# A change to a kernel

A Trainium2 kernel in raw Bass. Each change is traced through the code before it is run; then its result is given, and at the end why.

## The inputs

From the reference program:

~~~python
kernel_name = 'mk_flamingo_gated_d1_seqx_r8_e5e71d'
~~~

The reference program's inputs, by name, type and shape:

~~~text
x: float32 [32, 128, 128]
ctx_2048: float32 [32, 128, 256]
mask_BxS2_fk1: float32 [32, 128]
g_xattn: float32 [1]
g_ffn: float32 [1]
L0_xattn_W_src: float32 [256, 256]
L0_xattn_b_src: float32 [256]
L0_xattn_W_tgt: float32 [128, 128]
L0_xattn_b_tgt: float32 [128]
L0_xattn_W_out: float32 [128, 256]
L0_xattn_b_out: float32 [128]
L0_ffn_router_w: float32 [8, 128]
L0_ffn_w1: float32 [8, 128, 512]
L0_ffn_w2: float32 [8, 512, 128]
~~~

## The kernel

This version passes the check below. Parts that the changes do not touch are left out, as marked.

~~~python
from contextlib import ExitStack
import concourse.bass as bass
from concourse import mybir
F32 = mybir.dt.float32
BF16 = mybir.dt.bfloat16
U32 = mybir.dt.uint32
I32 = mybir.dt.int32
F32R = mybir.dt.float32r
ALU = mybir.AluOpType
ACT = mybir.ActivationFunctionType
AX = mybir.AxisListType
BATCH = 32
T = 128
D = 128
SRC = 256
FCH = SRC // 128
HEADS = 8
HD = D // HEADS
HALF = HEADS // 2
VPAD = 32
EXPERTS = 8
HID = 512
HCH = HID // 128
GROUP = 4
GROUPS = BATCH // GROUP
EPS = 1e-5
SCALE = float(HD) ** -0.5
MASKED = 1e30
LAG_PROJ = 4
LAG_SCORE = 6
LAG_PV = 7
LAG_O = 8
LAG_OUT = 3
LAG_ROUTE = 4
LAG_SEND = 5
STEADY = LAG_SEND
DRAINED = GROUPS + LAG_SEND + 1
ROW = D + 2
CAP = BATCH * T
REGION = CAP + 128
PICKS = 2 * BATCH * T
RING = 8
XRING = 4
LAG_UP = 2
LAG_HT = 3
LAG_DOWN = 4
SLOTS = -(-(PICKS // 128 + EXPERTS - 1) // RING) * RING
SPARE = SLOTS - PICKS // 128
NOWHERE = 1 << 20
W1_STEPS = range(GROUP, GROUP + EXPERTS)
def each_step(eng, body):
    for g in range(STEADY):
        for k in range(GROUP):
            body(g, k)
    with eng.Fori(STEADY, GROUPS) as g:
        for k in range(GROUP):
            body(g, k)
    for g in range(GROUPS, DRAINED):
        for k in range(GROUP):
            body(g, k)
def sequence(g, k, lag):
    n = GROUP * g + (k - lag)
    if isinstance(n, int) and not 0 <= n < BATCH:
        return None
    return n
def group(g, lag):
    n = g - lag
    if isinstance(n, int) and not 0 <= n < GROUPS:
        return None
    return n
def each_slot(eng, body):
    for r in range(RING):
        body(0, r)
    with eng.Fori(1, SLOTS // RING) as q:
        for r in range(RING):
            body(q, r)
    for r in range(LAG_DOWN):
        body(SLOTS // RING, r)
def slot_of(q, r, lag):
    j = RING * q + (r - lag)
    if isinstance(j, int) and not 0 <= j < SLOTS:
        return None
    return j
def wait(eng, sem, value):
    if not isinstance(value, int) or value > 0:
        eng.wait_ge(sem, value)
def gated_cross_attention_moe(nc, x, ctxT, mask, g_xattn, g_ffn, w_srcT, b_src, w_tgtT, b_tgt,
                              w_outT, b_out, routerT, w1, w2, ident_c, headmask_c, iota_c, dest_c, strict_c,
                              below_c, padmeta_c, rows, picked, out):
    with ExitStack() as stack:
        def sb(name, shape, dt=F32):
            return stack.enter_context(nc.sbuf_tensor(name, shape, dt))
        def bank(name, cols=512):
            return stack.enter_context(nc.psum_tensor(name, [128, cols], F32))
        def sem(name):
            return stack.enter_context(nc.semaphore(name))
        ident = sb("ident", [128, 128])
        headmask = sb("headmask", [128, HEADS])
        iota = sb("iota", [128, SLOTS + EXPERTS])
        iota8 = iota[:, 0:EXPERTS]
        dest = sb("dest", [128, BATCH, 2], I32)
        strict = sb("strict", [128, 128])
        strict_b = sb("strict_b", [128, 128], BF16)
        ones_b = sb("ones_b", [128, 128], BF16)
        below = sb("below", [128, EXPERTS, EXPERTS])
        padrow = sb("padrow", [128, ROW])
        regions = sb("regions", [128, EXPERTS])
        wsrc = sb("wsrc", [128, FCH, SRC])
        wtgt = sb("wtgt", [128, D])
        wout = sb("wout", [128, 2, D])
        wout_g = sb("wout_g", [128, 2, D])
        bkey = sb("bkey", [128, 1])
        bqry = sb("bqry", [128, 1])
        bval = sb("bval", [128, D])
        bout = sb("bout", [128, D])
        bout_g = sb("bout_g", [128, D])
        gates = sb("gates", [128, 2])
        tgates = sb("tgates", [128, 2])
        router = sb("router", [128, 128])
        w1s = sb("w1s", [128, EXPERTS, HID])
        w2s = sb("w2s", [128, EXPERTS, HCH, D])
        maskbc = sb("maskbc", [128, BATCH * T])
        maskrow = sb("maskrow", [1, BATCH * T])
        penalty = sb("penalty", [128, BATCH * T], BF16)
# ... lines 125 to 129 left out
        ctxs = sb("ctxs", [128, GROUP, FCH, T])
        xn = sb("xn", [128, GROUP, D])
        xnT = sb("xnT", [128, 2, T])
        kT = sb("kT", [128, 2, T])
        qT = sb("qT", [128, 2, T])
# ... lines 135 to 140 left out
        rsum = sb("rsum", [128, 2, HEADS])
        on = sb("on", [128, GROUP, D])
# ... lines 143 to 169 left out
        before = sb("before", [128, EXPERTS], BF16)
# ... lines 171 to 177 left out
        more = sb("more", [128, EXPERTS, BATCH])
        nslots = sb("nslots", [128, EXPERTS])
        upto = sb("upto", [128, EXPERTS, EXPERTS])
        ends = sb("ends", [128, EXPERTS])
        past = sb("past", [128, SLOTS, EXPERTS])
# ... lines 183 to 186 left out
        slot_row = sb("slot_row", [128, SLOTS], I32)
        slot_exp = sb("slot_exp", [128, SLOTS], I32)
        prow = sb("prow", [128, EXPERTS])
        pad_row = sb("pad_row", [128, EXPERTS], I32)
# ... lines 191 to 202 left out
        ps_proj = bank("ps_proj")
# ... lines 204 to 207 left out
        s_const = sem("s_const")
        s_ffnw = sem("s_ffnw")
        s_x = sem("s_x")
        s_ctx = [sem(f"s_ctx{i}") for i in range(GROUP)]
        s_zero = sem("s_zero")
        s_pool0 = sem("s_pool0")
        s_gate = sem("s_gate")
        s_setup = sem("s_setup")
        s_st1 = sem("s_st1")
# ... lines 217 to 226 left out
        s_v = sem("s_v")
# ... lines 228 to 258 left out
        s_pads = sem("s_pads")
        s_total = sem("s_total")
        s_plan = sem("s_plan")
# ... lines 262 to 279 left out
        ROUTE = 23
        STATS = 2 * GROUP
        POS = 5
        SEND = 16 * 2 * GROUP
        PLAN = 16
        x_v = x.rearrange("b t d -> t b d")
        out_v = out.rearrange("b t d -> t b d")
        picked_v = picked.rearrange("(b t k) d -> t b k d", t=T, k=2)
        mask_v = mask.rearrange("b t -> (b t)").unsqueeze(0)
        small = ((ident[:, :], ident_c), (headmask[:, :], headmask_c), (wtgt[:, :], w_tgtT),
                 (wsrc[:, :, :], w_srcT.rearrange("(c p) o -> p c o", p=128)),
                 (bkey[:, :], b_src[0:D].unsqueeze(1)),
                 (bqry[:, :], b_tgt.unsqueeze(1)),
                 (bval[:, :], b_src[D:2 * D].unsqueeze(0).broadcast_to([128, D])),
                 (bout[:, :], b_out.unsqueeze(0).broadcast_to([128, D])),
                 (gates[:, 0:1], g_xattn.unsqueeze(0).broadcast_to([128, 1])),
                 (gates[:, 1:2], g_ffn.unsqueeze(0).broadcast_to([128, 1])),
                 (wout[:, :, :], w_outT.rearrange("(c p) o -> p c o", p=128)),
                 (router[:, :], routerT),
                 (iota[:, :], iota_c),
                 (dest[:, :, :], dest_c),
                 (strict[:, :], strict_c),
                 (below[:, :, :], below_c),
                 (padrow[:, D:ROW].bitcast(I32), padmeta_c),
                 (maskrow[:, :], mask_v),
                 (maskbc[:, :], mask_v.broadcast_to([128, BATCH * T])))
        ALL_CONST = 16 * len(small)
        def flat(ap):
            return ap.rearrange("p a b -> p (a b)")
        def heads(ap):
            return ap.rearrange("p (h s) -> p h s", h=HALF)
        def seqs(ap):
            return ap.rearrange("p (b s) -> p b s", b=GROUP)
        block = stack.enter_context(nc.Block())
        @block.sync
        def _(sp):
            sp.dma_start(xs[:, 0:GROUP, :], x_v[:, 0:GROUP, :]).then_inc(s_x, 16)
            for dst, src in small:
                sp.dma_start(dst, src).then_inc(s_const, 16)
            for b in range(GROUP):
                sp.dma_start(ctxs[:, b, :, :], ctxT[:, b, :, :]).then_inc(s_ctx[b], 16)
            sp.dma_start(w1s[:, :, :], w1.rearrange("e d h -> d e h")).then_inc(s_ffnw, 16)
            sp.wait_ge(s_setup, 4)
            for i in range(SPARE):
                at = EXPERTS * REGION + 128 * i
                sp.dma_start(rows[at:at + 128, :], padrow[:, :]).then_inc(s_pads, 16)
            with sp.Fori(1, GROUPS) as g:
                sp.wait_ge(s_x, 16 * g)
                sp.dma_start(xs[:, bass.ds(GROUP * g, GROUP), :],
                             x_v[:, bass.ds(GROUP * g, GROUP), :]).then_inc(s_x, 16)
                for b in range(GROUP):
                    sp.wait_ge(s_proj, GROUP * g + (b - GROUP + 1))
                    sp.dma_start(ctxs[:, b, :, :],
                                 ctxT[:, bass.ds(GROUP * g + b, 1), :, :]
                                 .rearrange("p o c t -> p (o c) t")).then_inc(s_ctx[b], 16)
            for e in range(EXPERTS):
                sp.dma_start(w2s[:, e, :, :], w2[e, :, :].rearrange("(c p) d -> p c d", p=128)
                             ).then_inc(s_ffnw, 16)
            sp.wait_ge(s_plan, PLAN)
            sp.wait_ge(s_pads, 16 * SPARE)
            for e in range(EXPERTS):
                r = sp.value_load(pad_row[0:1, e:e + 1], min_val=0, max_val=EXPERTS * REGION - 128)
                sp.dma_start(rows[bass.ds(r, 128), :], padrow[:, :]).then_inc(s_pads, 16)
            sp.wait_ge(s_pads, 16 * (SPARE + EXPERTS))
            sp.wait_ge(s_send, SEND * GROUPS)
            def load(j, r, first):
                at = sp.value_load(slot_row[0:1, j:j + 1] if isinstance(j, int)
                                   else slot_row[0:1, bass.ds(j, 1)],
                                   min_val=0, max_val=(EXPERTS + 1) * REGION - 128)
                if not first:
                    sp.wait_ge(f_send[r], 2 * (j - r))
                sp.dma_start(xg[:, r, :], rows[bass.ds(at, 128), :]).then_inc(f_load[r], 16)
            for r in range(RING):
                load(r, r, True)
            with sp.Fori(1, SLOTS // RING) as q:
                for r in range(RING):
                    load(RING * q + r, r, False)
            for r in range(RING):
                sp.wait_ge(f_send[r], 16 * (SLOTS // RING))
            for j in range(2):
                sp.dma_start(yb[:, j, :, :, :], picked_v[:, GROUP * j:GROUP * (j + 1), :, :]
                             ).then_inc(s_yb[j], 16)
            with sp.Fori(1, GROUPS // 2) as q:
                for j in range(2):
                    G = 2 * q + j
                    sp.wait_ge(s_y2, G - 1)
                    sp.dma_start(yb[:, j, :, :, :], picked_v[:, bass.ds(GROUP * G, GROUP), :, :]
                                 ).then_inc(s_yb[j], 16)
            sp.wait_ge(s_out, 16 * GROUPS)
        @block.gpsimd
        def _(pool):
# ... lines 371 to 377 left out
            def step(g, k):
                G = group(g, 0)
                if k == 1 and G is not None:
                    pool.wait_ge(s_ln1, G + 1)
                    wait(pool, s_xn, GROUP * G)
                    nc.gpsimd.tensor_tensor(rs1[:, :], ve1[:, :], minus_half[:, :],
                                            ALU.pow).then_inc(s_rs1, 1)
                G = group(g, LAG_OUT)
                if k == 2 and G is not None:
                    pool.wait_ge(s_ln2, G + 1)
                    wait(pool, s_x2n, GROUP * G)
                    nc.gpsimd.tensor_tensor(rs2[:, :], ve2[:, :], minus_half[:, :],
                                            ALU.pow).then_inc(s_rs2, 1)
                G = group(g, LAG_SEND)
                if k in (0, 1) and G is not None:
                    pool.wait_ge(s_pos, POS * G + 4)
                    pool.wait_ge(s_rt, ROUTE * G + ROUTE)
                    pool.wait_ge(s_xr, 2 * G + 2)
                    settled()
                    for b in range(GROUP):
                        nc.gpsimd.indirect_dma_start(
                            out=rows, out_offset=bass.IndirectOffsetOnAxis(ap=posi[:, k, b:b + 1], axis=0),
                            in_=xr[:, k, b, :], in_offset=None).then_inc(s_send, 16)
                n = sequence(g, k, LAG_PROJ)
                if n is not None:
                    r = (k - LAG_PROJ) % 2
                    pool.wait_ge(s_k, n + 1)
                    wait(pool, s_sc, 2 * (n - 1))
                    nc.gpsimd.tensor_tensor(
                        kblk[:, r, :, :], kT[:, r, :].unsqueeze(1).broadcast_to([128, HEADS, T]),
                        headmask[:, :].unsqueeze(2).broadcast_to([128, HEADS, T]),
                        ALU.mult).then_inc(s_kb, 1)
                G = group(g, 0)
                if k == 3 and G is not None:
                    pool.wait_ge(s_xn, GROUP * G + GROUP)
                    nc.gpsimd.tensor_tensor(
                        xs[:, bass.ds(GROUP * G, GROUP), :], xs[:, bass.ds(GROUP * G, GROUP), :],
                        bout_g[:, :].unsqueeze(1).broadcast_to([128, GROUP, D]),
                        ALU.add).then_inc(s_xb, 1)
            pool.wait_ge(s_setup, 4)
            bound = pool.to_reg(PICKS - 1)
            carriers = []
            def settled():
                carriers.append(None)
                c = len(carriers) % 32
                return nc.gpsimd.tensor_tensor(pscratch[0:1, c:c + 1], minus_half[0:1, 0:1],
                                               minus_half[0:1, 0:1], ALU.add)
            each_step(pool, step)
            def send(j, r):
                pool.wait_ge(f_y, j + 1)
                wait(pool, f_settled, j)
                settled().then_inc(f_settled, 1)
                nc.gpsimd.indirect_dma_start(
                    out=picked, out_offset=bass.IndirectOffsetOnAxis(
                        ap=xg[:, r, D + 1:D + 2].bitcast(I32), axis=0),
                    in_=yo[:, r, :], in_offset=None, bounds_check=bound,
                    oob_is_err=False).then_inc(f_send[r], 16)
# ... lines 435 to 440 left out
        def _(act):
            act.wait_ge(s_const, ALL_CONST)
            nc.scalar.activation(tgates[:, :], gates[:, :], ACT.Tanh).then_inc(s_gate, 1)
            def step(g, k):
                G = group(g, LAG_ROUTE)
                if k == 2 and G is not None:
                    wait(act, s_send, SEND * G)
                    for i in range(2):
                        nc.scalar.activation(xr[:, i, :, 0:D], x2n[:, :, :], ACT.Copy).then_inc(s_xr, 1)
                n = sequence(g, k, LAG_PROJ)
                if n is not None:
                    act.wait_ge(s_xT, n + 1)
                    wait(act, s_proj, n - 1)
                    nc.scalar.activation(xnT[:, (k - LAG_PROJ) % 2, :], ps_xT[:, 0:T],
                                         ACT.Copy).then_inc(s_xnT, 1)
                G = group(g, LAG_OUT)
                if k == 0 and G is not None:
                    act.wait_ge(s_onTp, G + 1)
                    wait(act, s_oproj, G)
                    nc.scalar.activation(flat(onT[:, :, :]), ps_tail[:, :], ACT.Copy).then_inc(s_onT, 1)
                if k == 3 and G is not None:
                    act.wait_ge(s_x2Tp, G + 1)
                    wait(act, s_lg, G)
                    nc.scalar.activation(flat(x2nT[:, :, :]), ps_tail[:, :],
                                         ACT.Copy).then_inc(s_x2nT, 1)
                n = sequence(g, k, LAG_PV)
                if n is not None:
                    r = (k - LAG_PV) % 2
                    wait(act, s_pv, n - 1)
                    for h in range(2):
                        act.wait_ge(s_pT, 2 * n + (h + 1))
                        nc.scalar.activation(flat(probT[:, r, HALF * h:HALF * (h + 1), :]),
                                             ps_pT[h][:, :], ACT.Copy).then_inc(s_pTs, 1)
                n = sequence(g, k, LAG_SCORE)
                if n is not None:
                    r = (k - LAG_SCORE) % 2
                    for h in range(2):
                        act.wait_ge(s_cen, 2 * n + (h + 1))
                        p = flat(prob[:, r, HALF * h:HALF * (h + 1), :])
                        nc.scalar.activation(p, p, ACT.Exp, scale=SCALE).then_inc(s_exp, 1)
                G = group(g, LAG_ROUTE)
                if k == 2 and G is not None:
                    act.wait_ge(s_rt, ROUTE * G + 2)
                    nc.scalar.activation(flat(lexp[:, :, :]), flat(lcen[:, :, :]),
                                         ACT.Exp).then_inc(s_lexp, 1)
                if isinstance(g, int) and GROUP * g + k in W1_STEPS:
                    e = GROUP * g + k - W1_STEPS[0]
                    act.wait_ge(s_ffnw, 16)
                    nc.scalar.activation(w1h[:, e, :], w1s[:, e, :], ACT.Copy).then_inc(s_w1h, 1)
                n = sequence(g, k, LAG_PV)
                if n is not None:
                    act.wait_ge(s_pv, n + 1)
                    wait(act, s_o, n)
                    nc.scalar.activation(flat(oT[:, :, :]), ps_o[:, 0:2 * T], ACT.Copy).then_inc(s_oT, 1)
# ... lines 495 to 510 left out
            for G in range(GROUPS):
                act.wait_ge(s_y2, G + 1)
                act.dma_start(out_v[:, GROUP * G:GROUP * (G + 1), :],
                              xs[:, GROUP * G:GROUP * (G + 1), :]).then_inc(s_out, 16)
        @block.vector
        def _(dve):
            dve.wait_ge(s_const, ALL_CONST)
            dve.wait_ge(s_zero, 4)
            nc.vector.tensor_scalar(penalty[0:1, :], maskrow[:, :], -1.0, MASKED,
                                    ALU.add, ALU.mult).then_inc(s_setup, 1)
            dve.wait_ge(s_gate, 1)
            nc.vector.tensor_scalar(flat(wout_g[:, :, :]), flat(wout[:, :, :]), tgates[:, 0:1], None,
                                    ALU.mult).then_inc(s_setup, 1)
            nc.vector.tensor_scalar(bout_g[:, :], bout[:, :], tgates[:, 0:1], None,
                                    ALU.mult).then_inc(s_setup, 1)
            nc.vector.memset(before[:, :], 0.0)
            nc.vector.memset(ones_b[:, :], 1.0)
            nc.vector.memset(padrow[:, 0:D], 0.0)
            nc.vector.tensor_copy(strict_b[:, :], strict[:, :])
            nc.vector.tensor_scalar(regions[:, :], iota8, float(REGION), None, ALU.mult)
            dve.wait_ge(s_setup, 3)
            nc.vector.memset(rsum[:, :, :], 1.0).then_inc(s_setup, 1)
            dve.wait_ge(s_setup, 4)
            carriers = []
            def settled():
                carriers.append(None)
                c = len(carriers) % 32
                nc.vector.memset(scratch[:, c:c + 1], 0.0)
            def statistics(G, s, st, mv, ve, nm, done, used):
# ... lines 540 to 548 left out
                dve.wait_ge(s, STATS * G + STATS)
                nc.vector.tensor_scalar(nm[:, :], mv[:, :, 0], -1.0, None, ALU.mult).then_inc(done[0], 1)
                nc.vector.tensor_scalar(ve[:, :], mv[:, :, 1], EPS, None, ALU.add).then_inc(done[1], 1)
            def normalise(G, seqs_of, dst, nm, rs, done):
                for b in seqs_of:
                    nc.vector.tensor_scalar(
                        dst[:, b, :], xs[:, bass.ds(GROUP * G + b, 1), :].rearrange("p o d -> p (o d)"),
                        nm[:, b:b + 1], rs[:, b:b + 1], ALU.add, ALU.mult).then_inc(done, 1)
            def route(G):
                at = [0]
                def then(ins):
                    at[0] += 1
                    ins.then_inc(s_rt, 1)
                def done(back=0):
                    dve.wait_ge(s_rt, ROUTE * G + (at[0] - back))
                logits = seqs(ps_tail[:, :])[:, :, 0:EXPERTS]
                def per_expert(ap):
                    return ap.unsqueeze(2).broadcast_to([128, GROUP, EXPERTS])
# ... lines 567 to 630 left out
            def plan():
                at = [0]
                def then(ins):
                    at[0] += 1
                    ins.then_inc(s_plan, 1)
                    dve.wait_ge(s_plan, at[0])
# ... lines 637 to 645 left out
                then(nc.vector.tensor_tensor(
                    upto[:, :, :], below[:, :, :],
# ... lines 648 to 664 left out
            def step(g, k):
                G = group(g, LAG_SEND)
                if k == 0 and G is not None:
                    position(G)
                G = group(g, LAG_OUT)
# ... lines 670 to 675 left out
                G = group(g, 0)
# ... lines 677 to 698 left out
                if n is not None:
# ... lines 700 to 706 left out
                    nc.vector.tensor_tensor(
                        on[:, (k - LAG_O) % GROUP, :].rearrange("p (h c) -> p h c", c=HD),
                        o3[:, :, 0:HD], rsum[:, r, :].unsqueeze(2).broadcast_to([128, HEADS, HD]),
                        ALU.mult).then_inc(s_on, 1)
                n = sequence(g, k, LAG_PROJ)
                if n is not None:
                    r = (k - LAG_PROJ) % 2
                    cols = bass.ds(n * T, T)
                    dve.wait_ge(s_proj, n + 1)
                    wait(dve, s_kb, n - 1)
                    nc.vector.scalar_tensor_tensor(kT[:, r, :], ps_proj[:, 0:T], bkey[:, :],
                                                   maskbc[:, cols], ALU.add, ALU.mult).then_inc(s_k, 1)
                    wait(dve, s_sc, 2 * (n - 1))
                    nc.vector.scalar_tensor_tensor(qT[:, r, :], ps_proj[:, T:2 * T], bqry[:, :],
                                                   maskbc[:, cols], ALU.add, ALU.mult).then_inc(s_q, 1)
                    wait(dve, s_pv, n - 3)
                    nc.vector.tensor_tensor(
                        vals[:, (k - LAG_PROJ) % 4, :, 0:HD],
                        ps_proj[:, 2 * T:3 * T].rearrange("p (h c) -> p h c", c=HD),
                        bval[:, :].rearrange("p (h c) -> p h c", c=HD), ALU.add).then_inc(s_v, 1)
                    dve.wait_ge(s_xb, g)
                    x1 = xs[:, bass.ds(n, 1), :].rearrange("p o d -> p (o d)")
                    nc.vector.tensor_tensor(x1, ps_proj[:, 3 * T:4 * T], x1, ALU.add).then_inc(s_xo, 1)
                G = group(g, 0)
                if k == 0 and G is not None:
                    dve.wait_ge(s_x, 16 * (G + 1))
                    statistics(G, s_st1, st1, mv1, ve1, nm1, (s_nm1, s_ln1), s_xn)
                G = group(g, LAG_OUT)
# ... lines 735 to 741 left out
                G = group(g, LAG_ROUTE)
                if k == 2 and G is not None:
                    route(G)
                G = group(g, 0)
# ... lines 746 to 748 left out
                if isinstance(g, int) and GROUP * g + k in W1_STEPS:
# ... lines 750 to 777 left out
            def add_picks(q):
                for j in range(2):
                    G = 2 * q + j
                    x4 = xs[:, bass.ds(GROUP * G, GROUP), :]
                    dve.wait_ge(s_yb[j], 16 * (q + 1))
                    nc.vector.tensor_tensor(x4, x4, yb[:, j, :, 0, :], ALU.add).then_inc(s_y1, 1)
                    dve.wait_ge(s_y1, G + 1)
                    nc.vector.tensor_tensor(x4, x4, yb[:, j, :, 1, :], ALU.add).then_inc(s_y2, 1)
            with dve.Fori(0, GROUPS // 2) as q:
                add_picks(q)
        @block.tensor
        def _(pe):
            pe.wait_ge(s_const, ALL_CONST)
            pe.wait_ge(s_pool0, 2)
            pe.wait_ge(s_setup, 4)
            def step(g, k):
# ... lines 794 to 799 left out
                G = group(g, LAG_OUT)
# ... lines 801 to 812 left out
                G = group(g, LAG_ROUTE)
                if k == 2 and G is not None:
                    pe.wait_ge(s_x2nT, G + 1)
                    wait(pe, s_x2, min(G + 2, GROUPS) if isinstance(G, int) else G + 2)
                    wait(pe, s_pos, POS * (G - 1) + 1)
                    for b in range(GROUP):
                        last = nc.tensor.matmul(ps_tail[:, b * 128:(b + 1) * 128], x2nT[:, b, :],
                                                router[:, :], start=True, stop=True)
                    last.then_inc(s_lg, 1)
                n = sequence(g, k, LAG_SCORE)
                if n is not None:
                    r = (k - LAG_SCORE) % 2
                    pe.wait_ge(s_q, n + 1)
# ... lines 826 to 835 left out
                G = group(g, LAG_OUT)
# ... lines 837 to 860 left out
                if n is not None:
                    r = (k - LAG_PROJ) % 2
                    b = (k - LAG_PROJ) % GROUP
                    pe.wait_ge(s_xnT, n + 1)
                    pe.wait_ge(s_ctx[b], 16 * g)
                    wait(pe, s_xo, n)
                    for c in range(FCH):
                        nc.tensor.matmul(ps_proj[:, 0:T], wsrc[:, c, 0:D], ctxs[:, b, c, :],
                                         start=(c == 0), stop=(c == FCH - 1))
                    nc.tensor.matmul(ps_proj[:, T:2 * T], wtgt[:, :], xnT[:, r, :], start=True, stop=True)
# ... lines 871 to 873 left out
                    nc.tensor.matmul(ps_proj[:, 3 * T:4 * T], xnT[:, r, :], wout_g[:, 0, :],
                                     start=True, stop=True).then_inc(s_proj, 1)
                n = sequence(g, k, LAG_PV)
                if n is not None:
# ... lines 878 to 881 left out
                    for h in range(HEADS):
                        q = h % HALF
                        last = nc.tensor.matmul(
                            ps_o[VPAD * q:VPAD * (q + 1), (h // HALF) * T:(h // HALF + 1) * T],
                            vals[:, (k - LAG_PV) % 4, h, :], probT[:, r, h, :], start=True, stop=True)
                    last.then_inc(s_pv, 1)
                G = group(g, LAG_ROUTE)
                if k == 3 and G is not None:
                    pe.wait_ge(s_rt, ROUTE * G + 21)
                    pe.wait_ge(s_x2nT, min(G + 2, GROUPS) if isinstance(G, int) else G + 2)
# ... lines 892 to 909 left out
            def experts_of(first, count):
                at = (slot_exp[0:1, first:first + count] if isinstance(first, int)
                      else slot_exp[0:1, bass.ds(first, count)])
                _, values = nc.values_load_multi_w_load_instructions(
                    at, engines=[mybir.EngineType.PE], min_val=0, max_val=EXPERTS - 1,
                    skip_runtime_bounds_check_because="the plan takes the minimum with the last expert")
                return [bass.ds(v, 1) for v in values]
            turn = {}
            def work(q, r):
                if r == 0:
# ... lines 920 to 922 left out
                    turn["experts"], turn["first"] = experts_of(first, count), 0 if q is 0 else -LAG_DOWN
                def expert(lag):
                    return turn["experts"][r - lag - turn["first"]]
                j = slot_of(q, r, 0)
# ... lines 927 to 962 left out
def kernel(x, ctx_2048, mask_BxS2_fk1, g_xattn, g_ffn, L0_xattn_W_src, L0_xattn_b_src,
# ... lines 964 to 968 left out
    router = np.zeros((128, 128), np.float32)
    router[:, :EXPERTS] = np.asarray(L0_ffn_router_w).T
    ctx = np.asarray(ctx_2048)
    arrays = {
        "x": x, "ctxT": ctx.transpose(2, 0, 1).reshape(FCH, 128, BATCH, T).transpose(1, 2, 0, 3),
        "mask": mask_BxS2_fk1, "g_xattn": g_xattn, "g_ffn": g_ffn,
        "w_srcT": np.asarray(L0_xattn_W_src).T, "b_src": L0_xattn_b_src,
        "w_tgtT": np.asarray(L0_xattn_W_tgt).T, "b_tgt": L0_xattn_b_tgt,
        "w_outT": np.asarray(L0_xattn_W_out).T, "b_out": L0_xattn_b_out,
        "routerT": router, "w1": L0_ffn_w1, "w2": L0_ffn_w2,
        "ident_c": np.eye(128, dtype=np.float32),
        "headmask_c": np.kron(np.eye(HEADS), np.ones((HD, 1))).astype(np.float32),
        "iota_c": np.tile(np.arange(SLOTS + EXPERTS, dtype=np.float32), (128, 1)),
        "dest_c": (np.arange(PICKS, dtype=np.int32).reshape(BATCH, T, 2)).transpose(1, 0, 2),
        "strict_c": np.triu(np.ones((128, 128), np.float32), 1),
        "below_c": np.tile(np.tril(np.ones((EXPERTS, EXPERTS), np.float32)), (128, 1, 1)),
        "padmeta_c": np.tile(np.array([0, NOWHERE], np.int32), (128, 1)),
# ... lines 986 to 988 left out
    args = {k: nc.dram_tensor(k, a.shape, mybir.dt.from_np(a.dtype), kind="ExternalInput").ap()
            for k, a in arrays.items()}
    out = nc.dram_tensor("out", [BATCH, T, D], F32, kind="ExternalOutput").ap()
    rows = nc.dram_tensor("rows", [(EXPERTS + 1) * REGION, ROW], F32, kind="Internal").ap()
    picked = nc.dram_tensor("picked", [PICKS, D], F32, kind="Internal").ap()
    gated_cross_attention_moe(nc, out=out, rows=rows, picked=picked, **args)
# ... lines 995 to 997 left out
~~~

## The check

Each version is built for the chip and then run in the instruction-level simulator with its race detector on. The run must end, and the outputs must be finite and agree with the reference within bounds. A version can fail by a data race, a semaphore race, a deadlock, NaN or inf, wrong values, a read of memory that it has not written, or a refusal by the build. The simulator fills memory that was never written with NaN and refuses most reads of bytes that still belong to an earlier tile.

## Change 1, to the kernel above

~~~diff
--- before.py
+++ after.py
@@ -84,9 +84,8 @@
 def wait(eng, sem, value):
     if not isinstance(value, int) or value > 0:
         eng.wait_ge(sem, value)
-def gated_cross_attention_moe(nc, x, ctxT, mask, g_xattn, g_ffn, w_srcT, b_src, w_tgtT, b_tgt,
-                              w_outT, b_out, routerT, w1, w2, ident_c, headmask_c, iota_c, dest_c, strict_c,
-                              below_c, padmeta_c, rows, picked, out):
+def gated_cross_attention_moe(nc, x, ctxT, mask, weights, vectors, w1, w2, ident_c, tables_c,
+                              integers_c, rows, picked, out):
     with ExitStack() as stack:
         def sb(name, shape, dt=F32):
             return stack.enter_context(nc.sbuf_tensor(name, shape, dt))
@@ -95,28 +94,33 @@
         def sem(name):
             return stack.enter_context(nc.semaphore(name))
         ident = sb("ident", [128, 128])
-        headmask = sb("headmask", [128, HEADS])
-        iota = sb("iota", [128, SLOTS + EXPERTS])
+        tables = sb("tables", [128, HEADS + SLOTS + EXPERTS + 128 + EXPERTS * EXPERTS])
+        headmask = tables[:, 0:HEADS]
+        iota = tables[:, HEADS:HEADS + SLOTS + EXPERTS]
         iota8 = iota[:, 0:EXPERTS]
-        dest = sb("dest", [128, BATCH, 2], I32)
-        strict = sb("strict", [128, 128])
+        strict = tables[:, HEADS + SLOTS + EXPERTS:HEADS + SLOTS + EXPERTS + 128]
+        below = tables[:, HEADS + SLOTS + EXPERTS + 128:].rearrange("p (a b) -> p a b", a=EXPERTS)
+        integers = sb("integers", [128, PICKS // 128 + 2], I32)
+        dest = integers[:, 0:PICKS // 128].rearrange("p (b k) -> p b k", k=2)
+        padmeta = integers[:, PICKS // 128:]
         strict_b = sb("strict_b", [128, 128], BF16)
         ones_b = sb("ones_b", [128, 128], BF16)
-        below = sb("below", [128, EXPERTS, EXPERTS])
         padrow = sb("padrow", [128, ROW])
         regions = sb("regions", [128, EXPERTS])
-        wsrc = sb("wsrc", [128, FCH, SRC])
-        wtgt = sb("wtgt", [128, D])
-        wout = sb("wout", [128, 2, D])
+        wts = sb("wts", [128, FCH * SRC + D + 2 * D + 128 + 2])
+        wsrc = wts[:, 0:FCH * SRC].rearrange("p (c o) -> p c o", c=FCH)
+        wtgt = wts[:, FCH * SRC:FCH * SRC + D]
+        wout = wts[:, FCH * SRC + D:FCH * SRC + 3 * D]
+        router = wts[:, FCH * SRC + 3 * D:FCH * SRC + 3 * D + 128]
+        bkey = wts[:, FCH * SRC + 3 * D + 128:FCH * SRC + 3 * D + 129]
+        bqry = wts[:, FCH * SRC + 3 * D + 129:]
+        vecs = sb("vecs", [128, 2 * D + 2])
+        bval = vecs[:, 0:D]
+        bout = vecs[:, D:2 * D]
+        gates = vecs[:, 2 * D:]
         wout_g = sb("wout_g", [128, 2, D])
-        bkey = sb("bkey", [128, 1])
-        bqry = sb("bqry", [128, 1])
-        bval = sb("bval", [128, D])
-        bout = sb("bout", [128, D])
         bout_g = sb("bout_g", [128, D])
-        gates = sb("gates", [128, 2])
         tgates = sb("tgates", [128, 2])
-        router = sb("router", [128, 128])
         w1s = sb("w1s", [128, EXPERTS, HID])
         w2s = sb("w2s", [128, EXPERTS, HCH, D])
         maskbc = sb("maskbc", [128, BATCH * T])
@@ -205,7 +209,10 @@
         ps_tail = bank("ps_tail")
         ps_y = [ps_proj, ps_o]
         ps_x = [ps_xT, ps_tail]
-        s_const = sem("s_const")
+        s_ident = sem("s_ident")
+        s_wts = sem("s_wts")
+        s_tables = sem("s_tables")
+        s_mask = sem("s_mask")
         s_ffnw = sem("s_ffnw")
         s_x = sem("s_x")
         s_ctx = [sem(f"s_ctx{i}") for i in range(GROUP)]
@@ -213,6 +220,9 @@
         s_pool0 = sem("s_pool0")
         s_gate = sem("s_gate")
         s_setup = sem("s_setup")
+        s_pad0 = sem("s_pad0")
+        s_pen = sem("s_pen")
+        s_late = sem("s_late")
         s_st1 = sem("s_st1")
         s_nm1 = sem("s_nm1")
         s_ln1 = sem("s_ln1")
@@ -282,28 +292,12 @@
         POS = 5
         SEND = 16 * 2 * GROUP
         PLAN = 16
+        PAD_ROWS = 3
         x_v = x.rearrange("b t d -> t b d")
         out_v = out.rearrange("b t d -> t b d")
         picked_v = picked.rearrange("(b t k) d -> t b k d", t=T, k=2)
         mask_v = mask.rearrange("b t -> (b t)").unsqueeze(0)
-        small = ((ident[:, :], ident_c), (headmask[:, :], headmask_c), (wtgt[:, :], w_tgtT),
-                 (wsrc[:, :, :], w_srcT.rearrange("(c p) o -> p c o", p=128)),
-                 (bkey[:, :], b_src[0:D].unsqueeze(1)),
-                 (bqry[:, :], b_tgt.unsqueeze(1)),
-                 (bval[:, :], b_src[D:2 * D].unsqueeze(0).broadcast_to([128, D])),
-                 (bout[:, :], b_out.unsqueeze(0).broadcast_to([128, D])),
-                 (gates[:, 0:1], g_xattn.unsqueeze(0).broadcast_to([128, 1])),
-                 (gates[:, 1:2], g_ffn.unsqueeze(0).broadcast_to([128, 1])),
-                 (wout[:, :, :], w_outT.rearrange("(c p) o -> p c o", p=128)),
-                 (router[:, :], routerT),
-                 (iota[:, :], iota_c),
-                 (dest[:, :, :], dest_c),
-                 (strict[:, :], strict_c),
-                 (below[:, :, :], below_c),
-                 (padrow[:, D:ROW].bitcast(I32), padmeta_c),
-                 (maskrow[:, :], mask_v),
-                 (maskbc[:, :], mask_v.broadcast_to([128, BATCH * T])))
-        ALL_CONST = 16 * len(small)
+        GT = GROUP * T
         def flat(ap):
             return ap.rearrange("p a b -> p (a b)")
         def heads(ap):
@@ -313,16 +307,26 @@
         block = stack.enter_context(nc.Block())
         @block.sync
         def _(sp):
+            def row_of(at, highest):
+                return nc.values_load(
+                    at, engines=[mybir.EngineType.SP], min_val=0, max_val=highest,
+                    skip_runtime_bounds_check_because="no expert has more than CAP rows, and no "
+                    "slot past an expert's last one starts behind SPARE slots of zeros")
             sp.dma_start(xs[:, 0:GROUP, :], x_v[:, 0:GROUP, :]).then_inc(s_x, 16)
-            for dst, src in small:
-                sp.dma_start(dst, src).then_inc(s_const, 16)
-            for b in range(GROUP):
+            sp.dma_start(ident[:, :], ident_c).then_inc(s_ident, 16)
+            sp.dma_start(wts[:, :], weights).then_inc(s_wts, 16)
+            sp.dma_start(vecs[:, :], vectors.broadcast_to([128, 2 * D + 2])).then_inc(s_wts, 16)
+            for b in range(2):
                 sp.dma_start(ctxs[:, b, :, :], ctxT[:, b, :, :]).then_inc(s_ctx[b], 16)
+            sp.dma_start(maskbc[:, 0:GT], mask_v[:, 0:GT].broadcast_to([128, GT])).then_inc(s_mask, 16)
+            sp.dma_start(tables[:, :], tables_c).then_inc(s_tables, 16)
+            sp.dma_start(maskrow[:, :], mask_v).then_inc(s_tables, 16)
+            for b in range(2, GROUP):
+                sp.dma_start(ctxs[:, b, :, :], ctxT[:, b, :, :]).then_inc(s_ctx[b], 16)
+            sp.dma_start(maskbc[:, GT:BATCH * T], mask_v[:, GT:BATCH * T]
+                         .broadcast_to([128, BATCH * T - GT])).then_inc(s_mask, 16)
+            sp.dma_start(integers[:, :], integers_c).then_inc(s_tables, 16)
             sp.dma_start(w1s[:, :, :], w1.rearrange("e d h -> d e h")).then_inc(s_ffnw, 16)
-            sp.wait_ge(s_setup, 4)
-            for i in range(SPARE):
-                at = EXPERTS * REGION + 128 * i
-                sp.dma_start(rows[at:at + 128, :], padrow[:, :]).then_inc(s_pads, 16)
             with sp.Fori(1, GROUPS) as g:
                 sp.wait_ge(s_x, 16 * g)
                 sp.dma_start(xs[:, bass.ds(GROUP * g, GROUP), :],
@@ -335,17 +339,20 @@
             for e in range(EXPERTS):
                 sp.dma_start(w2s[:, e, :, :], w2[e, :, :].rearrange("(c p) d -> p c d", p=128)
                              ).then_inc(s_ffnw, 16)
+            sp.wait_ge(s_pad0, 2)
+            sp.dma_start(rows[EXPERTS * REGION:EXPERTS * REGION + 128 * SPARE, :]
+                         .rearrange("(i p) c -> p i c", p=128),
+                         padrow[:, :].unsqueeze(1).broadcast_to([128, SPARE, ROW])).then_inc(s_pads, 16)
+            sp.wait_ge(s_plan, PAD_ROWS)
+            for e in range(EXPERTS):
+                r = row_of(pad_row[0:1, e:e + 1], EXPERTS * REGION - 128)
+                sp.dma_start(rows[bass.ds(r, 128), :], padrow[:, :]).then_inc(s_pads, 16)
             sp.wait_ge(s_plan, PLAN)
-            sp.wait_ge(s_pads, 16 * SPARE)
-            for e in range(EXPERTS):
-                r = sp.value_load(pad_row[0:1, e:e + 1], min_val=0, max_val=EXPERTS * REGION - 128)
-                sp.dma_start(rows[bass.ds(r, 128), :], padrow[:, :]).then_inc(s_pads, 16)
-            sp.wait_ge(s_pads, 16 * (SPARE + EXPERTS))
+            sp.wait_ge(s_pads, 16 * (1 + EXPERTS))
             sp.wait_ge(s_send, SEND * GROUPS)
             def load(j, r, first):
-                at = sp.value_load(slot_row[0:1, j:j + 1] if isinstance(j, int)
-                                   else slot_row[0:1, bass.ds(j, 1)],
-                                   min_val=0, max_val=(EXPERTS + 1) * REGION - 128)
+                at = row_of(slot_row[0:1, j:j + 1] if isinstance(j, int)
+                            else slot_row[0:1, bass.ds(j, 1)], (EXPERTS + 1) * REGION - 128)
                 if not first:
                     sp.wait_ge(f_send[r], 2 * (j - r))
                 sp.dma_start(xg[:, r, :], rows[bass.ds(at, 128), :]).then_inc(f_load[r], 16)
@@ -382,6 +389,10 @@
                     wait(pool, s_xn, GROUP * G)
                     nc.gpsimd.tensor_tensor(rs1[:, :], ve1[:, :], minus_half[:, :],
                                             ALU.pow).then_inc(s_rs1, 1)
+                if isinstance(g, int) and (g, k) == (0, 2):
+                    pool.wait_ge(s_tables, 32)
+                    nc.gpsimd.tensor_scalar(penalty[0:1, :], maskrow[:, :], -1.0, MASKED,
+                                            ALU.add, ALU.mult).then_inc(s_pen, 1)
                 G = group(g, LAG_OUT)
                 if k == 2 and G is not None:
                     pool.wait_ge(s_ln2, G + 1)
@@ -405,16 +416,17 @@
                     wait(pool, s_sc, 2 * (n - 1))
                     nc.gpsimd.tensor_tensor(
                         kblk[:, r, :, :], kT[:, r, :].unsqueeze(1).broadcast_to([128, HEADS, T]),
-                        headmask[:, :].unsqueeze(2).broadcast_to([128, HEADS, T]),
+                        headmask.unsqueeze(2).broadcast_to([128, HEADS, T]),
                         ALU.mult).then_inc(s_kb, 1)
                 G = group(g, 0)
                 if k == 3 and G is not None:
+                    if isinstance(g, int) and g == 0:
+                        pool.wait_ge(s_setup, 2)
                     pool.wait_ge(s_xn, GROUP * G + GROUP)
                     nc.gpsimd.tensor_tensor(
                         xs[:, bass.ds(GROUP * G, GROUP), :], xs[:, bass.ds(GROUP * G, GROUP), :],
                         bout_g[:, :].unsqueeze(1).broadcast_to([128, GROUP, D]),
                         ALU.add).then_inc(s_xb, 1)
-            pool.wait_ge(s_setup, 4)
             bound = pool.to_reg(PICKS - 1)
             carriers = []
             def settled():
@@ -439,7 +451,7 @@
                     send(RING * q + r, r)
         @block.scalar
         def _(act):
-            act.wait_ge(s_const, ALL_CONST)
+            act.wait_ge(s_wts, 32)
             nc.scalar.activation(tgates[:, :], gates[:, :], ACT.Tanh).then_inc(s_gate, 1)
             def step(g, k):
                 G = group(g, LAG_ROUTE)
@@ -514,23 +526,6 @@
                               xs[:, GROUP * G:GROUP * (G + 1), :]).then_inc(s_out, 16)
         @block.vector
         def _(dve):
-            dve.wait_ge(s_const, ALL_CONST)
-            dve.wait_ge(s_zero, 4)
-            nc.vector.tensor_scalar(penalty[0:1, :], maskrow[:, :], -1.0, MASKED,
-                                    ALU.add, ALU.mult).then_inc(s_setup, 1)
-            dve.wait_ge(s_gate, 1)
-            nc.vector.tensor_scalar(flat(wout_g[:, :, :]), flat(wout[:, :, :]), tgates[:, 0:1], None,
-                                    ALU.mult).then_inc(s_setup, 1)
-            nc.vector.tensor_scalar(bout_g[:, :], bout[:, :], tgates[:, 0:1], None,
-                                    ALU.mult).then_inc(s_setup, 1)
-            nc.vector.memset(before[:, :], 0.0)
-            nc.vector.memset(ones_b[:, :], 1.0)
-            nc.vector.memset(padrow[:, 0:D], 0.0)
-            nc.vector.tensor_copy(strict_b[:, :], strict[:, :])
-            nc.vector.tensor_scalar(regions[:, :], iota8, float(REGION), None, ALU.mult)
-            dve.wait_ge(s_setup, 3)
-            nc.vector.memset(rsum[:, :, :], 1.0).then_inc(s_setup, 1)
-            dve.wait_ge(s_setup, 4)
             carriers = []
             def settled():
                 carriers.append(None)
@@ -549,6 +544,23 @@
                 dve.wait_ge(s, STATS * G + STATS)
                 nc.vector.tensor_scalar(nm[:, :], mv[:, :, 0], -1.0, None, ALU.mult).then_inc(done[0], 1)
                 nc.vector.tensor_scalar(ve[:, :], mv[:, :, 1], EPS, None, ALU.add).then_inc(done[1], 1)
+            def early_setup():
+                dve.wait_ge(s_gate, 1)
+                nc.vector.tensor_scalar(flat(wout_g[:, :, :]), wout, tgates[:, 0:1], None,
+                                        ALU.mult).then_inc(s_setup, 1)
+                nc.vector.tensor_scalar(bout_g[:, :], bout, tgates[:, 0:1], None,
+                                        ALU.mult).then_inc(s_setup, 1)
+            def late_setup():
+                nc.vector.memset(padrow[:, 0:D], 0.0).then_inc(s_pad0, 1)
+                nc.vector.memset(before[:, :], 0.0).then_inc(s_late, 1)
+                nc.vector.memset(ones_b[:, :], 1.0).then_inc(s_late, 1)
+                nc.vector.memset(rsum[:, :, :], 1.0).then_inc(s_late, 1)
+                dve.wait_ge(s_tables, 48)
+                nc.vector.tensor_copy(padrow[:, D:ROW].bitcast(I32), padmeta).then_inc(s_pad0, 1)
+                nc.vector.tensor_copy(strict_b[:, :], strict).then_inc(s_late, 1)
+                nc.vector.tensor_scalar(regions[:, :], iota8, float(REGION), None, ALU.mult).then_inc(s_late, 1)
+                dve.wait_ge(s_late, 5)
+                settled()
             def normalise(G, seqs_of, dst, nm, rs, done):
                 for b in seqs_of:
                     nc.vector.tensor_scalar(
@@ -644,7 +656,7 @@
                     srow[:, 0:BATCH].unsqueeze(1).broadcast_to([128, EXPERTS, BATCH]), ALU.is_gt))
                 then(nc.vector.tensor_reduce(nslots[:, :], more[:, :, :], AX.X, ALU.add))
                 then(nc.vector.tensor_tensor(
-                    upto[:, :, :], below[:, :, :],
+                    upto[:, :, :], below,
                     nslots[:, :].unsqueeze(1).broadcast_to([128, EXPERTS, EXPERTS]), ALU.mult))
                 then(nc.vector.tensor_reduce(ends[:, :], upto[:, :, :], AX.X, ALU.add))
                 then(nc.vector.tensor_tensor(
@@ -712,18 +724,20 @@
                 if n is not None:
                     r = (k - LAG_PROJ) % 2
                     cols = bass.ds(n * T, T)
+                    if isinstance(n, int) and n in (0, GROUP):
+                        dve.wait_ge(s_mask, 16 if n == 0 else 32)
                     dve.wait_ge(s_proj, n + 1)
                     wait(dve, s_kb, n - 1)
-                    nc.vector.scalar_tensor_tensor(kT[:, r, :], ps_proj[:, 0:T], bkey[:, :],
+                    nc.vector.scalar_tensor_tensor(kT[:, r, :], ps_proj[:, 0:T], bkey,
                                                    maskbc[:, cols], ALU.add, ALU.mult).then_inc(s_k, 1)
                     wait(dve, s_sc, 2 * (n - 1))
-                    nc.vector.scalar_tensor_tensor(qT[:, r, :], ps_proj[:, T:2 * T], bqry[:, :],
+                    nc.vector.scalar_tensor_tensor(qT[:, r, :], ps_proj[:, T:2 * T], bqry,
                                                    maskbc[:, cols], ALU.add, ALU.mult).then_inc(s_q, 1)
                     wait(dve, s_pv, n - 3)
                     nc.vector.tensor_tensor(
                         vals[:, (k - LAG_PROJ) % 4, :, 0:HD],
                         ps_proj[:, 2 * T:3 * T].rearrange("p (h c) -> p h c", c=HD),
-                        bval[:, :].rearrange("p (h c) -> p h c", c=HD), ALU.add).then_inc(s_v, 1)
+                        bval.rearrange("p (h c) -> p h c", c=HD), ALU.add).then_inc(s_v, 1)
                     dve.wait_ge(s_xb, g)
                     x1 = xs[:, bass.ds(n, 1), :].rearrange("p o d -> p (o d)")
                     nc.vector.tensor_tensor(x1, ps_proj[:, 3 * T:4 * T], x1, ALU.add).then_inc(s_xo, 1)
@@ -746,6 +760,10 @@
                 if k == 3 and G is not None:
                     wait(dve, s_xT, GROUP * G)
                     normalise(G, range(2, GROUP), xn, nm1, rs1, s_xn)
+                if isinstance(g, int) and (g, k) == (0, 1):
+                    early_setup()
+                if isinstance(g, int) and (g, k) == (1, 0):
+                    late_setup()
                 if isinstance(g, int) and GROUP * g + k in W1_STEPS:
                     e = GROUP * g + k - W1_STEPS[0]
                     dve.wait_ge(s_w1h, e + 1)
@@ -787,9 +805,7 @@
                 add_picks(q)
         @block.tensor
         def _(pe):
-            pe.wait_ge(s_const, ALL_CONST)
-            pe.wait_ge(s_pool0, 2)
-            pe.wait_ge(s_setup, 4)
+            pe.wait_ge(s_ident, 16)
             def step(g, k):
                 n = sequence(g, k, LAG_PROJ)
                 if n is not None:
@@ -817,11 +833,13 @@
                     wait(pe, s_pos, POS * (G - 1) + 1)
                     for b in range(GROUP):
                         last = nc.tensor.matmul(ps_tail[:, b * 128:(b + 1) * 128], x2nT[:, b, :],
-                                                router[:, :], start=True, stop=True)
+                                                router, start=True, stop=True)
                     last.then_inc(s_lg, 1)
                 n = sequence(g, k, LAG_SCORE)
                 if n is not None:
                     r = (k - LAG_SCORE) % 2
+                    if isinstance(n, int) and n == 0:
+                        pe.wait_ge(s_pen, 1)
                     pe.wait_ge(s_q, n + 1)
                     pe.wait_ge(s_kb, n + 1)
                     for h in range(2):
@@ -864,10 +882,12 @@
                     pe.wait_ge(s_xnT, n + 1)
                     pe.wait_ge(s_ctx[b], 16 * g)
                     wait(pe, s_xo, n)
+                    if isinstance(n, int) and n == 0:
+                        pe.wait_ge(s_setup, 1)
                     for c in range(FCH):
                         nc.tensor.matmul(ps_proj[:, 0:T], wsrc[:, c, 0:D], ctxs[:, b, c, :],
                                          start=(c == 0), stop=(c == FCH - 1))
-                    nc.tensor.matmul(ps_proj[:, T:2 * T], wtgt[:, :], xnT[:, r, :], start=True, stop=True)
+                    nc.tensor.matmul(ps_proj[:, T:2 * T], wtgt, xnT[:, r, :], start=True, stop=True)
                     for c in range(FCH):
                         nc.tensor.matmul(ps_proj[:, 2 * T:3 * T], ctxs[:, b, c, :], wsrc[:, c, D:2 * D],
                                          start=(c == 0), stop=(c == FCH - 1))
@@ -888,6 +908,8 @@
                 G = group(g, LAG_ROUTE)
                 if k == 3 and G is not None:
                     pe.wait_ge(s_rt, ROUTE * G + 21)
+                    if isinstance(G, int) and G == 0:
+                        pe.wait_ge(s_late, 5)
                     pe.wait_ge(s_x2nT, min(G + 2, GROUPS) if isinstance(G, int) else G + 2)
                     nc.tensor.matmul(ps_tail[:, 0:GROUP * EXPERTS], strict_b[:, :], flat(sel_b[:, :, :]),
                                      start=True, stop=False)
@@ -920,7 +942,8 @@
                     first = RING * q - LAG_DOWN if not isinstance(q, int) or q > 0 else 0
                     last = SLOTS if isinstance(q, int) and q == SLOTS // RING else RING * q + RING - LAG_UP
                     count = RING - LAG_UP + LAG_DOWN if not isinstance(q, int) else last - first
-                    turn["experts"], turn["first"] = experts_of(first, count), 0 if q is 0 else -LAG_DOWN
+                    turn["experts"] = experts_of(first, count)
+                    turn["first"] = 0 if isinstance(q, int) and q == 0 else -LAG_DOWN
                 def expert(lag):
                     return turn["experts"][r - lag - turn["first"]]
                 j = slot_of(q, r, 0)
@@ -969,20 +992,25 @@
     router = np.zeros((128, 128), np.float32)
     router[:, :EXPERTS] = np.asarray(L0_ffn_router_w).T
     ctx = np.asarray(ctx_2048)
+    b_src, b_tgt, b_out = (np.asarray(a) for a in (L0_xattn_b_src, L0_xattn_b_tgt, L0_xattn_b_out))
+    def chunks(a):
+        return np.concatenate([a[:128], a[128:]], axis=1)
+    dest = np.arange(PICKS, dtype=np.int32).reshape(BATCH, T, 2).transpose(1, 0, 2).reshape(T, -1)
     arrays = {
         "x": x, "ctxT": ctx.transpose(2, 0, 1).reshape(FCH, 128, BATCH, T).transpose(1, 2, 0, 3),
-        "mask": mask_BxS2_fk1, "g_xattn": g_xattn, "g_ffn": g_ffn,
-        "w_srcT": np.asarray(L0_xattn_W_src).T, "b_src": L0_xattn_b_src,
-        "w_tgtT": np.asarray(L0_xattn_W_tgt).T, "b_tgt": L0_xattn_b_tgt,
-        "w_outT": np.asarray(L0_xattn_W_out).T, "b_out": L0_xattn_b_out,
-        "routerT": router, "w1": L0_ffn_w1, "w2": L0_ffn_w2,
+        "mask": mask_BxS2_fk1,
+        "weights": np.concatenate([
+            chunks(np.asarray(L0_xattn_W_src).T), np.asarray(L0_xattn_W_tgt).T,
+            chunks(np.asarray(L0_xattn_W_out).T), router, b_src[:D, None], b_tgt[:, None]], axis=1),
+        "vectors": np.concatenate([b_src[D:], b_out, np.asarray(g_xattn), np.asarray(g_ffn)])[None, :],
+        "w1": L0_ffn_w1, "w2": L0_ffn_w2,
         "ident_c": np.eye(128, dtype=np.float32),
-        "headmask_c": np.kron(np.eye(HEADS), np.ones((HD, 1))).astype(np.float32),
-        "iota_c": np.tile(np.arange(SLOTS + EXPERTS, dtype=np.float32), (128, 1)),
-        "dest_c": (np.arange(PICKS, dtype=np.int32).reshape(BATCH, T, 2)).transpose(1, 0, 2),
-        "strict_c": np.triu(np.ones((128, 128), np.float32), 1),
-        "below_c": np.tile(np.tril(np.ones((EXPERTS, EXPERTS), np.float32)), (128, 1, 1)),
-        "padmeta_c": np.tile(np.array([0, NOWHERE], np.int32), (128, 1)),
+        "tables_c": np.concatenate([
+            np.kron(np.eye(HEADS), np.ones((HD, 1))), np.tile(np.arange(SLOTS + EXPERTS), (128, 1)),
+            np.triu(np.ones((128, 128)), 1),
+            np.tile(np.tril(np.ones((EXPERTS, EXPERTS))).reshape(1, -1), (128, 1))],
+            axis=1).astype(np.float32),
+        "integers_c": np.concatenate([dest, np.tile(np.array([0, NOWHERE], np.int32), (128, 1))], axis=1),
     }
     nc = bacc.Bacc("TRN2", target_bir_lowering=False, num_devices=1)
     arrays = {k: np.ascontiguousarray(a) for k, a in arrays.items()}
~~~

### Trace

1. The diff, in order:
   - Signature and SBUF: constants packed into `tables` (HEADS + SLOTS+EXPERTS + 128 + 64 columns), `integers` (66 columns), `wts` (512+128+256+128+2 = 1026) and `vecs` (258).
   - Semaphores: `s_const` is split into `s_ident`, `s_wts`, `s_tables`, `s_mask`; `s_pad0`, `s_pen`, `s_late` are new.
   - `small` is gone; `PAD_ROWS = 3` and `GT` = 512 are new.
   - SP: new load order, `maskbc` in two DMAs, one spare-row DMA, pad rows after `s_plan` 3, `row_of`.
   - Pool: `penalty` row 0 at (0,2); the `s_setup` 4 wait goes, and a `s_setup` 2 wait guards `bout_g`.
   - ACT: waits `s_wts` 32.
   - DVE: opening setup goes; `early_setup` at (0,1), `late_setup` at (1,0), `s_mask` waits at n = 0 and 4.
   - PE: opening waits become `s_ident` 16; later waits on `s_setup`, `s_pen`, `s_late`.
   - `plan` operand, `turn["first"]`, host arrays.

2. Packed layouts. `wts` is filled by `chunks(W_src.T)` (2×256 columns), W_tgt.T (128), `chunks(W_out.T)` (256), router (128), two bias columns: 1026 in the same order as the slices. `wsrc[:, c, 0:D]` reads column 256c, the chunk c block. `vecs` is 128+128+1+1 = 258. `tables` and `below` follow the host concatenation; `integers` is 64+2. Offsets agree. Growth is small because the old tensors leave.

3. Who guards `vecs` and `wts`? ACT waits `s_wts` 32, the total of the only two increments, then Tanh raises `s_gate`. DVE `early_setup` waits `s_gate` 1 and raises `s_setup` twice. PE at n = 0 waits `s_setup` 1 before reading `wsrc`, `wtgt` and `wout_g`, of which `wout_g` is the first increment. DVE's `bkey`, `bqry` and `bval` reads follow its own `s_gate` wait. The router matmul is later on the PE queue. All ordered by a full count.

4. Can the early waits form a cycle? DVE at (0,1) needs only ACT, which needs only DMAs. Pool at (0,3) waits `s_setup` 2, given at (0,1), and `s_xn` 4, given by DVE at (0,3) after `s_rs1`. PE n = 0 is at (1,0), later than both. `late_setup` at (1,0) waits for 48 on `s_tables`, from SP DMAs issued without any earlier wait. `s_late` gets before, ones, rsum, strict_b and regions = 5, then DVE waits 5. `s_pad0` gets 2. `s_pen` 1 comes from Pool at (0,2). No cycle in the printed lines.

5. Removed waits `s_zero` 4 and `s_pool0` 2. The Pool memsets are among the left-out lines. Pool's `s_rs1` increment follows them on Pool, and DVE needs `s_rs1` to normalise; PE needs `s_pen` before scores. Completion on Pool waits for all eight cores, and each core takes instructions in turn, so these increments stand behind each core's earlier share. Whether Pool itself waits before reading `minus_half` or overwriting `penalty` row 0 is not shown; left open.

6. `rsum` is set in (1,0) and first used at n = 0 of LAG_O, step 8, (2,0), after the `s_late` wait. `strict_b` and `ones_b` on PE follow `s_late` 5 at the first route. `padrow` is read by SP after `s_pad0` 2. These are covered.

7. `maskbc`. The SP lines are:
   - `sp.dma_start(maskbc[:, 0:GT], ...).then_inc(s_mask, 16)`
   - `sp.dma_start(maskbc[:, GT:BATCH * T], ...).then_inc(s_mask, 16)`

   Between them stand `tables`, `maskrow` and two `ctxs` loads, with no wait. Both can be in flight together, so the semaphore goes from 0 to 32. At n = 0 DVE runs `dve.wait_ge(s_mask, 16 if n == 0 else 32)`. Can 16 be made of other increments than the first DMA's? The Trainium skill's DMA page states that each of the k engines posts its own +1, that completion is not FIFO per issuing engine, and that two in-flight DMAs on one semaphore let a wait pass before the first has landed. For example, 15 from the first and 1 from the second satisfy 16 while some partitions of `maskbc[:, 0:512]` are unwritten. Nothing on SP orders the second issue behind DVE's wait.

8. Does some other wait order it? DVE at n = 0 also needs `s_proj` 1, hence `s_ctx[0]` and `s_wts`. None of these is raised by either mask DMA, and sharing SP's queue gives no completion order. The suspicion stays: a wait that different increments can meet.

9. `s_tables` has the same form. `tables`, `maskrow` and `integers` each add 16 with no SP wait between. Pool at (0,2) runs `pool.wait_ge(s_tables, 32)` to read `maskrow`, and later `headmask` from `tables`. With 16 + 15 + 1 the count is 32 while a part of `maskrow` is still open. Its third increment, from `integers`, is unordered against that wait. The 48 wait on DVE is the full total and is sound.

10. Contrast of counts elsewhere. In the group loop SP waits `s_x` 16·g before its next x DMA, so that count is never ambiguous. `s_ctx` has one semaphore per slot. `s_ffnw` 16 is waited by ACT at steps 4 to 11, while the `w2s` DMAs come after the SP loop: its last trip waits `s_proj` 29 to 32, which needs `s_xnT` 29 and more from ACT, long past step 11. That one closes, unlike steps 7 and 9.

11. `s_pads`: 1 spare DMA plus 8 pad DMAs, waited only at 16·9, the full total. The spare DMA's destination `[128 rows × SPARE]` views as p, i, c, matching the broadcast source. Spare rows start at EXPERTS·REGION, while pad starts are bounded by EXPERTS·REGION−128, so no overlap.

12. `PAD_ROWS = 3`: that `pad_row` is complete after three `s_plan` increments depends on left-out plan lines. `row_of` with a bounds-check reason matches the form used in `experts_of`. `turn["first"]` is 0 only for integer q = 0, the same value as before.

13. Forecast. The layouts, setup ordering and totals hold. The partial counts, `s_tables` 32 of 48 and `s_mask` 16 of 32, are waits on semaphores with further DMAs in flight, and this holds on every schedule. The Pool wait at (0,2) comes first, the DVE one at (1,0) after it. A semaphore race is the expected report, ahead of any data race that follows from it.

Verdict before the run: it fails with a semaphore race (chance of passing: 17 in 100).

### Result

The version failed with a semaphore race.

~~~text
SemaphoreRace: DVE (I-1572) waits for semaphore $103 s_mask >= 16, which can be met by SP (I-58) (incremented it to 16) and also by SP (I-63) (incremented it to 32): on hardware the wait may pass after either.
~~~

## Trying a fix

Step 7 found this fault. DVE (I-1572) is the 16 wait at n = 0; SP (I-58) and SP (I-63) are the two `maskbc` loads that raise `s_mask` to 16 and 32. Step 9's `s_tables` 32 of 48 has the same slip, so both semaphores are split.

~~~diff
--- before.py
+++ after.py
@@ -214,4 +214,6 @@
         s_tables = sem("s_tables")
         s_mask = sem("s_mask")
+        s_mask_rest = sem("s_mask_rest")
+        s_integers = sem("s_integers")
         s_ffnw = sem("s_ffnw")
         s_x = sem("s_x")
@@ -325,6 +327,6 @@
                 sp.dma_start(ctxs[:, b, :, :], ctxT[:, b, :, :]).then_inc(s_ctx[b], 16)
             sp.dma_start(maskbc[:, GT:BATCH * T], mask_v[:, GT:BATCH * T]
-                         .broadcast_to([128, BATCH * T - GT])).then_inc(s_mask, 16)
-            sp.dma_start(integers[:, :], integers_c).then_inc(s_tables, 16)
+                         .broadcast_to([128, BATCH * T - GT])).then_inc(s_mask_rest, 16)
+            sp.dma_start(integers[:, :], integers_c).then_inc(s_integers, 16)
             sp.dma_start(w1s[:, :, :], w1.rearrange("e d h -> d e h")).then_inc(s_ffnw, 16)
             with sp.Fori(1, GROUPS) as g:
@@ -556,5 +558,6 @@
                 nc.vector.memset(ones_b[:, :], 1.0).then_inc(s_late, 1)
                 nc.vector.memset(rsum[:, :, :], 1.0).then_inc(s_late, 1)
-                dve.wait_ge(s_tables, 48)
+                dve.wait_ge(s_tables, 32)
+                dve.wait_ge(s_integers, 16)
                 nc.vector.tensor_copy(padrow[:, D:ROW].bitcast(I32), padmeta).then_inc(s_pad0, 1)
                 nc.vector.tensor_copy(strict_b[:, :], strict).then_inc(s_late, 1)
@@ -726,5 +729,5 @@
                     cols = bass.ds(n * T, T)
                     if isinstance(n, int) and n in (0, GROUP):
-                        dve.wait_ge(s_mask, 16 if n == 0 else 32)
+                        dve.wait_ge(s_mask if n == 0 else s_mask_rest, 16)
                     dve.wait_ge(s_proj, n + 1)
                     wait(dve, s_kb, n - 1)
~~~

Each wait now asks for the full total of its semaphore: 16 for either part of `maskbc`, 32 for `tables` and `maskrow`, 16 for `integers`. DVE still waits for all three table loads in `late_setup`. Two more semaphores are needed, which is likely within the 256 on the core, of which some are reserved. The main risk is a second fault behind the first: the dropped `s_zero` and `s_pool0` waits rest on left-out Pool lines. Chance of passing: 77 in 100.

The patched version passed the check.

The run confirms that the split totals satisfy the check; the patched version was not run on a chip. The patch cures the fault: all the loads keep their places and may still overlap, and no order is added beyond what the reads need. It gives up only two more semaphores. The `s_tables` half was not tested alone. The forecast's worry about `s_zero` and `s_pool0` guessed at left-out Pool lines; no fault showed there.

## Why change 1 failed

Where DMA loads raise a semaphore, a load's increment that a `wait_ge` does not count is safe only when it is ordered after the wait or after the increments that the wait counted. The increments of the second `maskbc` load were ordered after neither, and nor were those of the `integers` load, the third on `s_tables`, against Pool's wait for 32. The Trainium skill's page on DMA gives the reason: a transfer's 16 is a sum of separate engine completions.

A chip would be exposed too. `kT` and `qT` could be formed from columns of `maskbc` that have not landed. Before the change every printed wait on `s_const` was for `ALL_CONST`, the full total.

The trace in hindsight. Steps 7 and 8 decided it; the 15 + 1 arithmetic rests on the page on DMA, not on the message.

Step 10 is false in "its last trip waits `s_proj` 29 to 32". With g = 7, `GROUP * g + (b - GROUP + 1)` gives 25 to 28, so "needs `s_xnT` 29 and more" becomes 25 to 28. That is still long past step 11, and the closure stands.

Step 9's fault, `s_tables` 32 of 48, was not run to a report: the message names only `s_mask`, though step 13 put the Pool wait first. The patched version lacks it, because `integers` now raises `s_integers` and 32 is the total of `s_tables`.

Steps 5 and 12 rested on left-out lines.

To carry over. When one wait for a full total of DMA loads is split into earlier partial waits, check for each semaphore that every further DMA raising it is ordered after the partial wait, or after the increments which that wait counts.
